# A change to a kernel

A Trainium2 kernel in raw Bass. Each change is traced through the code before it is run; then its result is given, and at the end why.

## The inputs

The reference program's inputs, by name, type and shape:

~~~text
x: float32 [8, 1024, 128]
adj: float32 [8, 1024, 1024]
L0_gnn_eps: float32 [1]
L0_gnn_W1: float32 [128, 256]
L0_gnn_b1: float32 [256]
L0_gnn_W2: float32 [256, 128]
L0_gnn_b2: float32 [128]
L0_ffn_router_w1: float32 [128, 64]
L0_ffn_router_b1: float32 [64]
L0_ffn_router_w2: float32 [64, 6]
L0_ffn_router_b2: float32 [6]
L0_ffn_expert_w1: float32 [6, 128, 128]
L0_ffn_expert_b1: float32 [6, 128]
L0_ffn_expert_w2: float32 [6, 128, 128]
L0_ffn_expert_b2: float32 [6, 128]
L0_ffn_expert_w3: float32 [6, 128, 128]
L0_ffn_expert_b3: float32 [6, 128]
~~~

## The kernel

This version passes the check below.

~~~python
from contextlib import ExitStack
import concourse.bass as bass
from concourse import mybir
F32 = mybir.dt.float32
F32R = mybir.dt.float32r
ALU = mybir.AluOpType
ACT = mybir.ActivationFunctionType
AX = mybir.AxisListType.X
P = 128
TN = 512
KT = TN // P
LN_EPS = 1e-5
SEL = 32
def build(nc, x, adj, eps, W1, b1, W2, b2, rw1, rb1, rw2, rb2, ew1, eb1, ew2, eb2, ew3, eb3, out):
    B, N, D = x.shape
    HID = W1.shape[1]
    NH = HID // P
    RH = rw1.shape[1]
    E = ew1.shape[0]
    HALVES = N // TN
    TILES = B * HALVES
    Q = 4
    MB = N // (Q * 32)
    RB = TN // 32
    QC = N // Q
    assert D == P and HALVES == 2 and RH <= P and E * 4 <= SEL
    ctx = ExitStack()
    with ctx:
        def sb(name, shape, dt=F32):
            return ctx.enter_context(nc.sbuf_tensor(name, shape, dt))
        def sem(name):
            return ctx.enter_context(nc.semaphore(name))
        ident = sb("ident", [P, P])
        eps_eye = sb("eps_eye", [P, Q, 32])
        eps_col = sb("eps_col", [P, 1])
        half_neg = sb("half_neg", [P, MB])
        first = sb("first", [P, E])
        zero_col = sb("zero_col", [P, 1])
        W1_raw = sb("W1_raw", [P, HID])
        W1_hi, W1_lo = sb("W1_hi", [P, HID], F32R), sb("W1_lo", [P, HID], F32R)
        W2_sb = sb("W2_sb", [P, NH, P])
        bias_rows = sb("bias_rows", [32, P])
        bias_cols = sb("bias_cols", [P, 32])
        cols, i = {}, 0
        for name, n in (("b1", NH), ("b2", 1), ("rb1", 1), ("eb1", E), ("eb2", E), ("eb3", E)):
            cols[name] = bias_cols[:, i:i + n], slice(i, i + n)
            i += n
        assert i <= 32
        b1_col, b2_col, rb1_col, eb1_col, eb2_col, eb3_col = (c for c, _ in cols.values())
        rw1_raw = sb("rw1_raw", [P, P])
        rw1_hi, rw1_lo = sb("rw1_hi", [P, P], F32R), sb("rw1_lo", [P, P], F32R)
        rw2_sb = sb("rw2_sb", [P, E])
        rb2_row = sb("rb2_row", [P, E])
        e1_raw = sb("e1_raw", [P, E, P])
        e1_hi, e1_lo = sb("e1_hi", [P, E, P], F32R), sb("e1_lo", [P, E, P], F32R)
        e2_sb = sb("e2_sb", [P, E, P])
        e3_sb = sb("e3_sb", [P, E, P])
        neg_eb2 = sb("neg_eb2", [P, E])
        cT = sb("cT", [P, E])
        cT_hi = sb("cT_hi", [P, E], F32R)
        cT_stack = sb("cT_stack", [P, P])
        c_stack = sb("c_stack", [P, P], F32R)
        diag_step = QC + 32
        raw = sb("raw", [P, 2, RB * QC + MB * 32])
        adjT = sb("adjT", [P, 2, MB, TN])
        x_perm = sb("x_perm", [P, MB, P])
        xn = sb("xn", [P, MB, P])
        x_nat = sb("x_nat", [P, 2, KT, P])
        bn1 = sb("bn1", [P, MB, 6])
        mv1 = sb("mv1", [P, MB, 2])
        ve1 = sb("ve1", [P, MB])
        rstd1 = sb("rstd1", [P, MB])
        hT_hi, hT_lo = sb("hT_hi", [P, TN], F32R), sb("hT_lo", [P, TN], F32R)
        h1T = sb("h1T", [P, NH, TN])
        goT = sb("goT", [P, TN])
        x2 = sb("x2", [P, 2, KT, P])
        bn2 = sb("bn2", [P, KT, 6])
        mv2 = sb("mv2", [P, KT, 2])
        ve2 = sb("ve2", [P, KT])
        rstd2 = sb("rstd2", [P, KT])
        xn2 = sb("xn2", [P, KT, P])
        xT_hi, xT_lo = sb("xT_hi", [P, 2, TN], F32R), sb("xT_lo", [P, 2, TN], F32R)
        rhT = sb("rhT", [P, TN])
        lg, lgd, ex, pr, pr2 = (sb(n, [P, KT, E]) for n in ("lg", "lgd", "ex", "pr", "pr2"))
        tie, top1, top2, g1, g2 = (sb(n, [P, KT, E]) for n in ("tie", "top1", "top2", "g1", "g2"))
        mx, sm, m1, m2, kk, dm, ed, den, w1, w2 = (
            sb(n, [P, KT]) for n in ("mx", "sm", "m1", "m2", "kk", "dm", "ed", "den", "w1", "w2"))
        gate_hi = sb("gate_hi", [P, KT, E], F32R)
        gates = sb("gates", [P, KT, P])
        gT_stack = sb("gT_stack", [P, TN], F32R)
        gT = sb("gT", [SEL, TN])
        gate_row = sb("gate_row", [1, E, TN])
        gate_all = sb("gate_all", [P, E, TN])
        h1e = sb("h1e", [P, 2, TN])
        h2e = sb("h2e", [P, 2, TN])
        accT = sb("accT", [P, TN])
        y = sb("y", [P, 2, KT, P])
        bank = [ctx.enter_context(nc.psum_tensor(f"bank{i}", [P, TN], F32)) for i in range(8)]
        z1, z2, acc = bank[0:2], bank[2:4], bank[4]
        FA, FB, FC = bank[5:8]
        s_w = sem("weights_in")
        s_apart = sem("waits_passed")
        s_ident = sem("identity")
        s_setup = sem("setup_dve")
        s_setup_pe = sem("setup_pe")
        s_ready = sem("constants_ready")
        s_raw = [sem("adj_in_even"), sem("adj_in_odd")]
        s_xp = sem("x_perm_in")
        s_xnat = [sem("x_nat_in_even"), sem("x_nat_in_odd")]
        s_out = [sem("y_out_even"), sem("y_out_odd")]
        s_diag = sem("diagonal_added")
        s_tp = sem("adj_transposed")
        s_ln1 = sem("ln1_steps")
        s_ve1 = sem("var1_ready")
        s_rstd1 = sem("rstd1_ready")
        s_xn = sem("xn_ready")
        s_agg = sem("agg_done")
        s_hhi = sem("h_hi_ready")
        s_hlo = sem("h_lo_ready")
        s_g1 = sem("gin1_done")
        s_h1 = sem("h1_ready")
        s_g2 = sem("gin2_done")
        s_go = sem("gin_out_ready")
        s_tr = sem("gin_out_in_rows")
        s_ln2 = sem("ln2_steps")
        s_ve2 = sem("var2_ready")
        s_rstd2 = sem("rstd2_ready")
        s_xn2 = sem("xn2_ready")
        s_tr2 = sem("xn2_transposed")
        s_xhi = sem("xT_hi_ready")
        s_xlo = sem("xT_lo_ready")
        s_rt = sem("router1_done")
        s_rh = sem("router_hidden_ready")
        s_lg = sem("logits_done")
        s_rs = sem("routing_steps")
        s_ex = sem("exp_done")
        s_gates = sem("gates_ready")
        s_gt = sem("gates_transposed")
        s_gte = sem("gates_copied")
        s_grow = sem("gate_row_in")
        s_gb = sem("gates_broadcast")
        s_z1 = sem("expert1_done")
        s_h1e = sem("expert_h1_ready")
        s_z2 = sem("expert2_done")
        s_h2e = sem("expert_h2_ready")
        s_l3 = sem("expert3_done")
        s_acc = sem("experts_summed")
        s_acce = sem("acc_copied")
        s_ft = sem("acc_in_rows")
        s_fin = sem("y_ready")
        def after(t, ahead):
            b, h = t
            return b + (h + ahead) // 2, (h + ahead) % 2
        def at(t, per_tile, more=0):
            b, h = t
            return b * (2 * per_tile) + (per_tile * h + more)
        def over_tiles(engine, body):
            with engine.Fori(0, B - 1) as b:
                body((b, 0), True, True)
                body((b, 1), True, True)
            body((B - 1, 0), True, False)
            body((B - 1, 1), False, False)
        def wait_apart(engine, semaphore, value):
            engine.wait_ge(semaphore, value)
            engine.sem_inc(s_apart)
        class Steps:
            def __init__(self, engine, semaphore, base):
                self.engine, self.semaphore, self.base, self.n = engine, semaphore, base, 0
            def then(self, instruction, apart=False):
                instruction.then_inc(self.semaphore, 1)
                self.n += 1
                if apart:
                    wait_apart(self.engine, self.semaphore, self.base + self.n)
                else:
                    self.engine.wait_ge(self.semaphore, self.base + self.n)
        WEIGHT_LOADS = 7 + 8
        block = ctx.enter_context(nc.Block())
        @block.sync
        def _(sp):
            def load_adj(t):
                b, h = t
                src = adj[b, h * TN:(h + 1) * TN, :].rearrange("(k i) (q c) -> q i k c", i=32, q=Q)
                for q in range(Q):
                    dst = raw[32 * q:32 * q + 32, h, 0:RB * QC].rearrange("p (k c) -> p k c", c=QC)
                    sp.dma_start(dst, src[q]).then_inc(s_raw[h], 16)
            def load_x_perm(b):
                src = x[b].rearrange("(q m j) d -> q j m d", q=Q, m=MB)
                for q in range(Q):
                    sp.dma_start(x_perm[32 * q:32 * q + 32, :, :], src[q]).then_inc(s_xp, 16)
            def load_x_nat(t):
                b, h = t
                sp.dma_start(x_nat[:, h], x[b, h * TN:(h + 1) * TN, :].rearrange("(k p) d -> p k d", p=P)) \
                    .then_inc(s_xnat[h], 16)
            for h in range(2):
                sp.sem_inc(s_out[h], 16)
            load_x_perm(0)
            load_adj((0, 0))
            loads = [
                (eps_col[:, :], eps.rearrange("(a n) -> a n", a=1).broadcast_to([P, 1])),
                (W1_raw[:, :], W1),
                (W2_sb[:, :, :], W2.rearrange("(c p) n -> p c n", p=P)),
                (rb2_row[:, :], rb2.rearrange("(a n) -> a n", a=1).broadcast_to([P, E])),
                (e1_raw[:, :, :], ew1.rearrange("e d h -> d e h")),
                (e2_sb[:, :, :], ew2.rearrange("e d h -> d e h")),
                (e3_sb[:, :, :], ew3.rearrange("e d h -> d e h")),
            ]
            for dst, src in loads:
                sp.dma_start(dst, src).then_inc(s_w, 16)
            sp.wait_ge(s_setup, 3)
            sp.dma_start(rw1_raw[:, 0:RH], rw1).then_inc(s_w, 16)
            rows = {name: bias_rows[where, :] for name, (_, where) in cols.items()}
            sp.dma_start(rows["b1"], b1.rearrange("(c p) -> c p", p=P)).then_inc(s_w, 16)
            sp.dma_start(rows["b2"], b2.rearrange("(a p) -> a p", a=1)).then_inc(s_w, 16)
            sp.dma_start(rows["rb1"][:, 0:RH], rb1.rearrange("(a p) -> a p", a=1)).then_inc(s_w, 16)
            for name, rows_in in (("eb1", eb1), ("eb2", eb2), ("eb3", eb3)):
                sp.dma_start(rows[name], rows_in).then_inc(s_w, 16)
            sp.dma_start(rw2_sb[0:RH, :], rw2).then_inc(s_w, 16)
            load_x_nat((0, 0))
            load_adj((0, 1))
            load_x_nat((0, 1))
            def tile(t, front, prep):
                b, h = t
                if prep:
                    wait_apart(sp, s_tp, at(t, MB, MB))
                    load_adj(after(t, 2))
                    if h == 0:
                        wait_apart(sp, s_xn, b + 1)
                        load_x_perm(b + 1)
                    wait_apart(sp, s_xn2, at(t, 1, 1))
                    load_x_nat(after(t, 2))
                wait_apart(sp, s_gte, at(t, 2, 2))
                wait_apart(sp, s_gb, at(t, E, 1))
                sp.dma_start(gate_row[0:1, :, :], gT[3 * E:4 * E, :]).then_inc(s_grow, 16)
                wait_apart(sp, s_fin, at(t, 1, 2))
                sp.dma_start(out[b, h * TN:(h + 1) * TN, :].rearrange("(k p) d -> p k d", p=P), y[:, h]) \
                    .then_inc(s_out[h], 16)
            over_tiles(sp, tile)
            for h in range(2):
                sp.wait_ge(s_out[h], 16 * B + 16)
        @block.gpsimd
        def _(pool):
            nc.gpsimd.memset(ident[:, :], 0.0).then_inc(s_ident, 1)
            nc.gpsimd.memset(half_neg[:, :], -0.5).then_inc(s_ident, 1)
            pool.wait_ge(s_ident, 2)
            nc.gpsimd.affine_select(out=ident[:, :], in_=ident[:, :], compare_op=ALU.not_equal, fill=1.0,
                                    base=0, pattern=[[-1, P]], channel_multiplier=1).then_inc(s_ident, 1)
            def add_diagonal(t):
                b, h = t
                pool.wait_ge(s_raw[h], b * (16 * Q) + 16 * Q)
                for q in range(2 * h, 2 * h + 2):
                    at0 = (q - 2 * h) * MB * QC
                    d = raw[:, h, at0:at0 + MB * diag_step].rearrange("p (m f) -> p m f", f=diag_step)[:, :, 0:32]
                    e = eps_eye[:, q, :].unsqueeze(1).broadcast_to([P, MB, 32])
                    nc.gpsimd.tensor_tensor(d, d, e, ALU.add).then_inc(s_diag, 1)
            def rsqrt1(b):
                pool.wait_ge(s_ve1, b + 1)
                nc.gpsimd.tensor_tensor(rstd1[:, :], ve1[:, :], half_neg[:, :], ALU.pow).then_inc(s_rstd1, 1)
            def rsqrt2(t):
                pool.wait_ge(s_ve2, at(t, 1, 1))
                nc.gpsimd.tensor_tensor(rstd2[:, :], ve2[:, :], half_neg[:, 0:KT], ALU.pow).then_inc(s_rstd2, 1)
            pool.sem_inc(s_gb, 1)
            rsqrt1(0)
            pool.wait_ge(s_ready, 1)
            add_diagonal((0, 0))
            add_diagonal((0, 1))
            rsqrt2((0, 0))
            def tile(t, front, prep):
                b, h = t
                pool.wait_ge(s_grow, at(t, 16, 16))
                wait_apart(pool, s_h2e, at(t, E, 1))
                for e in range(E):
                    nc.gpsimd.partition_broadcast(gate_all[:, e, :], gate_row[0:1, e, :], P).then_inc(s_gb, 1)
                if prep:
                    add_diagonal(after(t, 2))
                if front:
                    rsqrt2(after(t, 1))
                if prep and h == 0:
                    rsqrt1(b + 1)
            over_tiles(pool, tile)
        def ln_stats(dve, steps, bn, mv, ve, src, n):
            for k in range(n):
                last = nc.vector.bn_stats(bn[:, k, :], src[:, k, :])
            steps.then(last, apart=True)
            for k in range(n):
                last = nc.vector.bn_aggr(mv[:, k, :], bn[:, k, :])
            steps.then(last)
            return nc.vector.tensor_scalar(ve[:, :], mv[:, :, 1], LN_EPS, None, ALU.add)
        LN_STEPS = 2
        ROUTE_STEPS, ROUTE_LESS_MAX, ROUTE_LESS_TOP = 25, 3, 14
        @block.vector
        def _(dve):
            def split(dst_hi, dst_lo, src):
                nc.vector.tensor_copy(dst_hi, src).then_inc(s_setup, 1)
                split.n += 1
                dve.wait_ge(s_setup, split.n)
                return nc.vector.tensor_tensor(dst_lo, src, dst_hi.bitcast(F32), ALU.subtract)
            dve.sem_inc(s_h2e, 1)
            dve.sem_inc(s_fin, 1)
            nc.vector.memset(rw1_raw[:, :], 0.0).then_inc(s_setup, 1)
            nc.vector.memset(bias_rows[:, :], 0.0).then_inc(s_setup, 1)
            nc.vector.memset(rw2_sb[:, :], 0.0).then_inc(s_setup, 1)
            nc.vector.memset(gates[:, :, :], 0.0).then_inc(s_setup, 1)
            nc.vector.memset(cT_stack[:, :], 0.0).then_inc(s_setup, 1)
            for e in range(E):
                nc.vector.memset(first[:, e:e + 1], float(E - e)).then_inc(s_setup, 1)
            split.n = 5 + E
            def transpose_adj(t, m0, m1):
                b, h = t
                for m in range(m0, m1):
                    if m == 0:
                        dve.wait_ge(s_diag, at(t, 2, 2))
                        if not (isinstance(b, int) and b == 0):
                            dve.wait_ge(s_agg, at(t, 1, -1))
                    src = raw[:, h, 0:RB * QC].rearrange("p (k m j) -> p m k j", m=MB, j=32)[:, m]
                    nc.vector.transpose(adjT[:, h, m, :].rearrange("p (k i) -> p k i", i=32), src) \
                        .then_inc(s_tp, 1)
            def ln1_stats(b):
                dve.wait_ge(s_xp, b * (16 * Q) + 16 * Q)
                steps = Steps(dve, s_ln1, b * LN_STEPS)
                ln_stats(dve, steps, bn1, mv1, ve1, x_perm, MB).then_inc(s_ve1, 1)
            def ln1_norm(b):
                dve.wait_ge(s_rstd1, b + 1)
                if not (isinstance(b, int) and b == 0):
                    dve.wait_ge(s_agg, b * 2)
                for m in range(MB):
                    last = nc.vector.tensor_scalar(xn[:, m, :], x_perm[:, m, :], mv1[:, m, 0:1],
                                                   rstd1[:, m:m + 1], ALU.subtract, ALU.mult)
                last.then_inc(s_xn, 1)
            def h_lo(t):
                dve.wait_ge(s_hhi, at(t, 1, 1))
                nc.vector.tensor_tensor(hT_lo[:, :], FA[:, :], hT_hi[:, :].bitcast(F32), ALU.subtract) \
                    .then_inc(s_hlo, 1)
            def x_lo(t):
                dve.wait_ge(s_xhi, at(t, 1, 1))
                nc.vector.tensor_tensor(xT_lo[:, t[1], :], FC[:, :], xT_hi[:, t[1], :].bitcast(F32),
                                        ALU.subtract).then_inc(s_xlo, 1)
            def residual_and_stats(t):
                b, h = t
                dve.wait_ge(s_tr, at(t, 1, 1))
                dve.wait_ge(s_xnat[h], b * 16 + 16)
                steps = Steps(dve, s_ln2, at(t, LN_STEPS + 1))
                steps.then(nc.vector.tensor_tensor(x2[:, h].rearrange("p k d -> p (k d)"), FB[:, :],
                                                   x_nat[:, h].rearrange("p k d -> p (k d)"), ALU.add))
                ln_stats(dve, steps, bn2, mv2, ve2, x2[:, h], KT).then_inc(s_ve2, 1)
                assert steps.n == LN_STEPS + 1
            def norm2(t):
                h = t[1]
                dve.wait_ge(s_rstd2, at(t, 1, 1))
                for k in range(KT):
                    last = nc.vector.tensor_scalar(xn2[:, k, :], x2[:, h, k, :], mv2[:, k, 0:1],
                                                   rstd2[:, k:k + 1], ALU.subtract, ALU.mult)
                last.then_inc(s_xn2, 1)
            def expert_gate(t, e):
                dve.wait_ge(s_z2, at(t, E, e + 1))
                dve.wait_ge(s_gb, at(t, E, e + 2))
                if e >= 2:
                    dve.wait_ge(s_l3, at(t, E, e - 1))
                nc.vector.scalar_tensor_tensor(out=h2e[:, e % 2, :], in0=z2[e % 2][:, :],
                                               scalar=neg_eb2[:, e:e + 1], in1=gate_all[:, e, :],
                                               op0=ALU.max, op1=ALU.mult).then_inc(s_h2e, 1)
            def finish(t):
                b, h = t
                dve.wait_ge(s_ft, at(t, 1, 1))
                dve.wait_ge(s_out[h], b * 16 + 16)
                nc.vector.tensor_tensor(y[:, h].rearrange("p k d -> p (k d)"), FB[:, :],
                                        x2[:, h].rearrange("p k d -> p (k d)"), ALU.add).then_inc(s_fin, 1)
            def wide(v):
                return v.unsqueeze(2).broadcast_to([P, KT, E])
            def route(t, between=None):
                TT, v = nc.vector.tensor_tensor, nc.vector
                steps = Steps(dve, s_rs, at(t, ROUTE_STEPS))
                dve.wait_ge(s_lg, at(t, 1, 1))
                firsts = first[:, :].unsqueeze(1).broadcast_to([P, KT, E])
                bias = rb2_row[:, :].unsqueeze(1).broadcast_to([P, KT, E])
                steps.then(TT(lg[:, :, :], FB[:, 0:KT * E].rearrange("p (k e) -> p k e", e=E), bias, ALU.add))
                steps.then(v.reduce_max(mx[:, :], lg[:, :, :], AX))
                steps.then(TT(lgd[:, :, :], lg[:, :, :], wide(mx[:, :]), ALU.subtract))
                if between is not None:
                    between()
                dve.wait_ge(s_ex, at(t, 2, 1))
                steps.then(v.reduce_sum(sm[:, :], ex[:, :, :], AX))
                steps.then(v.reciprocal(den[:, :], sm[:, :]))
                steps.then(TT(pr[:, :, :], ex[:, :, :], wide(den[:, :]), ALU.mult))
                steps.then(v.reduce_max(m1[:, :], pr[:, :, :], AX))
                def pick(dst, probs, top):
                    steps.then(TT(tie[:, :, :], probs, wide(top), ALU.is_equal))
                    steps.then(TT(tie[:, :, :], tie[:, :, :], firsts, ALU.mult))
                    steps.then(v.reduce_max(kk[:, :], tie[:, :, :], AX))
                    return TT(dst, tie[:, :, :], wide(kk[:, :]), ALU.is_equal)
                steps.then(pick(top1[:, :, :], pr[:, :, :], m1[:, :]))
                steps.then(v.scalar_tensor_tensor(out=pr2[:, :, :], in0=top1[:, :, :], scalar=-4.0,
                                                  in1=pr[:, :, :], op0=ALU.mult, op1=ALU.add))
                steps.then(v.reduce_max(m2[:, :], pr2[:, :, :], AX))
                steps.then(TT(dm[:, :], m2[:, :], m1[:, :], ALU.subtract))
                steps.then(pick(top2[:, :, :], pr2[:, :, :], m2[:, :]))
                return steps
            def route_end(t, steps):
                TT, v = nc.vector.tensor_tensor, nc.vector
                dve.wait_ge(s_ex, at(t, 2, 2))
                steps.then(v.tensor_scalar(den[:, :], ed[:, :], 1.0, None, ALU.add))
                steps.then(v.reciprocal(w1[:, :], den[:, :]))
                steps.then(TT(w2[:, :], ed[:, :], w1[:, :], ALU.mult))
                steps.then(TT(g1[:, :, :], top1[:, :, :], wide(w1[:, :]), ALU.mult))
                steps.then(TT(g2[:, :, :], top2[:, :, :], wide(w2[:, :]), ALU.mult))
                steps.then(TT(gates[:, :, 3 * E:4 * E], g1[:, :, :], g2[:, :, :], ALU.add))
                steps.then(v.tensor_copy(gate_hi[:, :, :], gates[:, :, 3 * E:4 * E]))
                v.tensor_copy(gates[:, :, 0:E], gate_hi[:, :, :].bitcast(F32))
                v.tensor_copy(gates[:, :, 2 * E:3 * E], gate_hi[:, :, :].bitcast(F32))
                TT(gates[:, :, E:2 * E], gates[:, :, 3 * E:4 * E], gate_hi[:, :, :].bitcast(F32),
                   ALU.subtract).then_inc(s_gates, 1)
                assert steps.n == ROUTE_STEPS, steps.n
            ln1_stats(0)
            dve.wait_ge(s_w, 16 * WEIGHT_LOADS)
            dve.wait_ge(s_setup, split.n)
            dve.wait_ge(s_ident, 3)
            nc.vector.tensor_scalar(eps_col[:, :], eps_col[:, :], 1.0, None, ALU.add).then_inc(s_setup, 1)
            split.n += 1
            dve.wait_ge(s_setup, split.n)
            nc.vector.tensor_scalar(eps_eye[:, :, :].rearrange("p q j -> p (q j)"), ident[:, :], eps_col[:, 0:1], None, ALU.mult) \
                .then_inc(s_ready, 1)
            ln1_norm(0)
            dve.wait_ge(s_setup_pe, 1)
            nc.vector.tensor_copy(bias_cols[:, :], FC[:, 0:32]).then_inc(s_setup, 1)
            split.n += 1
            dve.wait_ge(s_setup, split.n)
            nc.vector.tensor_scalar(neg_eb2[:, :], eb2_col, -1.0, None, ALU.mult).then_inc(s_ready, 1)
            split(W1_hi[:, :], W1_lo[:, :], W1_raw[:, :])
            split(rw1_hi[:, :], rw1_lo[:, :], rw1_raw[:, :])
            split(e1_hi[:, :, :], e1_lo[:, :, :], e1_raw[:, :, :])
            dve.wait_ge(s_setup_pe, 2)
            nc.vector.tensor_tensor(cT[:, :], FC[:, 0:E], eb3_col, ALU.add).then_inc(s_setup, 1)
            split.n += 1
            dve.wait_ge(s_setup, split.n)
            split(cT_hi[:, :], cT_stack[:, 2 * E:3 * E], cT[:, :])
            nc.vector.tensor_copy(cT_stack[:, 0:E], cT_hi[:, :].bitcast(F32))
            nc.vector.tensor_copy(cT_stack[:, E:2 * E], cT_hi[:, :].bitcast(F32)).then_inc(s_ready, 1)
            dve.wait_ge(s_setup_pe, 3)
            nc.vector.tensor_copy(c_stack[:, :], FC[:, 0:P]).then_inc(s_ready, 1)
            transpose_adj((0, 0), 0, MB)
            h_lo((0, 0))
            transpose_adj((0, 1), 0, MB)
            residual_and_stats((0, 0))
            norm2((0, 0))
            x_lo((0, 0))
            route_end((0, 0), route((0, 0)))
            def tile(t, front, prep):
                b, h = t
                f, p2 = after(t, 1), after(t, 2)
                if front:
                    h_lo(f)
                expert_gate(t, 0)
                if prep:
                    transpose_adj(p2, 0, 2)
                expert_gate(t, 1)
                if prep:
                    transpose_adj(p2, 2, 3)
                expert_gate(t, 2)
                if prep:
                    transpose_adj(p2, 3, 4)
                if front:
                    residual_and_stats(f)
                expert_gate(t, 3)
                if front:
                    norm2(f)
                if prep:
                    transpose_adj(p2, 4, 5)
                expert_gate(t, 4)
                if prep:
                    if h == 0:
                        ln1_stats(b + 1)
                    transpose_adj(p2, 5, 6)
                if front:
                    x_lo(f)
                expert_gate(t, 5)
                if prep:
                    if h == 0:
                        ln1_norm(b + 1)
                    transpose_adj(p2, 6, MB)
                if front:
                    steps = route(f, lambda: finish(t))
                    route_end(f, steps)
                else:
                    finish(t)
            over_tiles(dve, tile)
        @block.scalar
        def _(act):
            def h_hi(t):
                act.wait_ge(s_agg, at(t, 1, 1))
                nc.scalar.activation(hT_hi[:, :], FA[:, :], ACT.Copy).then_inc(s_hhi, 1)
            def h1(t):
                for c in range(NH):
                    act.wait_ge(s_g1, at(t, NH, c + 1))
                    nc.scalar.activation(h1T[:, c, :], (FB, FC)[c][:, :], ACT.Relu, bias=b1_col[:, c:c + 1]) \
                        .then_inc(s_h1, 1)
            def gin_out(t):
                act.wait_ge(s_g2, at(t, 1, 1))
                nc.scalar.activation(goT[:, :], FA[:, :], ACT.Identity, bias=b2_col[:, 0:1]).then_inc(s_go, 1)
            def x_hi(t):
                act.wait_ge(s_tr2, at(t, 1, 1))
                nc.scalar.activation(xT_hi[:, t[1], :], FC[:, :], ACT.Copy).then_inc(s_xhi, 1)
            def router_hidden(t):
                act.wait_ge(s_rt, at(t, 1, 1))
                nc.scalar.activation(rhT[:, :], FA[:, :], ACT.Relu, bias=rb1_col[:, 0:1]).then_inc(s_rh, 1)
            def exps(t):
                act.wait_ge(s_rs, at(t, ROUTE_STEPS, ROUTE_LESS_MAX))
                nc.scalar.activation(ex[:, :, :], lgd[:, :, :], ACT.Exp).then_inc(s_ex, 1)
                act.wait_ge(s_rs, at(t, ROUTE_STEPS, ROUTE_LESS_TOP))
                nc.scalar.activation(ed[:, :], dm[:, :], ACT.Exp).then_inc(s_ex, 1)
            def copy_gates(t):
                act.wait_ge(s_gt, at(t, 1, 1))
                nc.scalar.activation(gT_stack[:, :], FC[:, :], ACT.Copy).then_inc(s_gte, 1)
                act.wait_ge(s_gb, at(t, E, 1))
                nc.scalar.activation(gT[:, :], FC[0:SEL, :], ACT.Copy).then_inc(s_gte, 1)
            def expert_h1(t, e):
                act.wait_ge(s_z1, at(t, E, e + 1))
                if e >= 2:
                    act.wait_ge(s_z2, at(t, E, e - 1))
                nc.scalar.activation(h1e[:, e % 2, :], z1[e % 2][:, :], ACT.Relu, bias=eb1_col[:, e:e + 1]) \
                    .then_inc(s_h1e, 1)
            def copy_acc(t):
                act.wait_ge(s_acc, at(t, 1, 1))
                nc.scalar.activation(accT[:, :], acc[:, :], ACT.Copy).then_inc(s_acce, 1)
            act.wait_ge(s_ready, 2)
            h_hi((0, 0))
            h1((0, 0))
            gin_out((0, 0))
            x_hi((0, 0))
            router_hidden((0, 0))
            exps((0, 0))
            expert_h1((0, 0), 0)
            def tile(t, front, prep):
                f = after(t, 1)
                copy_gates(t)
                if front:
                    h_hi(f)
                expert_h1(t, 1)
                if front:
                    h1(f)
                expert_h1(t, 2)
                if front:
                    gin_out(f)
                expert_h1(t, 3)
                expert_h1(t, 4)
                expert_h1(t, 5)
                if front:
                    x_hi(f)
                    router_hidden(f)
                copy_acc(t)
                if front:
                    exps(f)
                    expert_h1(f, 0)
            over_tiles(act, tile)
        @block.tensor
        def _(pe):
            mm = nc.tensor.matmul
            def three_pass(dst, w_hi, w_lo, m_hi, m_lo):
                mm(dst, w_lo, m_hi, start=True, stop=False)
                mm(dst, w_hi, m_lo, start=False, stop=False)
                return mm(dst, w_hi, m_hi, start=False, stop=True)
            def aggregate(t, m0, m1):
                b, h = t
                if m0 == 0 and h == 0:
                    pe.wait_ge(s_xn, b + 1)
                for m in range(m0, m1):
                    pe.wait_ge(s_tp, at(t, MB, m + 1))
                    last = mm(FA[:, :], xn[:, m, :], adjT[:, h, m, :], start=(m == 0), stop=(m == MB - 1))
                if m1 == MB:
                    last.then_inc(s_agg, 1)
            def gin1(t):
                pe.wait_ge(s_hlo, at(t, 1, 1))
                for c in range(NH):
                    w = slice(c * P, (c + 1) * P)
                    three_pass((FB, FC)[c][:, :], W1_hi[:, w], W1_lo[:, w], hT_hi[:, :], hT_lo[:, :]) \
                        .then_inc(s_g1, 1)
            def gin2(t):
                for c in range(NH):
                    pe.wait_ge(s_h1, at(t, NH, c + 1))
                    last = mm(FA[:, :], W2_sb[:, c, :], h1T[:, c, :], start=(c == 0), stop=(c == NH - 1))
                last.then_inc(s_g2, 1)
            def transposes(dst, src):
                for k in range(KT):
                    last = nc.tensor.transpose(dst[:, k * P:(k + 1) * P], src(k), ident[:, :])
                return last
            def gin_out_rows(t):
                pe.wait_ge(s_go, at(t, 1, 1))
                transposes(FB, lambda k: goT[:, k * P:(k + 1) * P]).then_inc(s_tr, 1)
            def xn2_transposed(t):
                pe.wait_ge(s_xn2, at(t, 1, 1))
                transposes(FC, lambda k: xn2[:, k, :]).then_inc(s_tr2, 1)
            def router1(t):
                h = t[1]
                pe.wait_ge(s_xlo, at(t, 1, 1))
                three_pass(FA[:, :], rw1_hi[:, :], rw1_lo[:, :], xT_hi[:, h, :], xT_lo[:, h, :]).then_inc(s_rt, 1)
            def logits(t):
                pe.wait_ge(s_rh, at(t, 1, 1))
                for k in range(KT):
                    last = mm(FB[:, k * E:(k + 1) * E], rhT[:, k * P:(k + 1) * P], rw2_sb[:, :],
                              start=True, stop=True)
                last.then_inc(s_lg, 1)
            def gates_transposed(t):
                pe.wait_ge(s_gates, at(t, 1, 1))
                transposes(FC, lambda k: gates[:, k, :]).then_inc(s_gt, 1)
            def expert1(t, e):
                h = t[1]
                if e >= 2:
                    pe.wait_ge(s_h1e, at(t, E, e - 1))
                three_pass(z1[e % 2][:, :], e1_hi[:, e, :], e1_lo[:, e, :], xT_hi[:, h, :], xT_lo[:, h, :]) \
                    .then_inc(s_z1, 1)
            def expert2(t, e):
                pe.wait_ge(s_h1e, at(t, E, e + 1))
                if e >= 2:
                    pe.wait_ge(s_h2e, at(t, E, e))
                mm(z2[e % 2][:, :], e2_sb[:, e, :], h1e[:, e % 2, :], start=True, stop=True).then_inc(s_z2, 1)
            def expert3(t, e):
                pe.wait_ge(s_h2e, at(t, E, e + 2))
                mm(acc[:, :], e3_sb[:, e, :], h2e[:, e % 2, :], start=(e == 0), stop=False).then_inc(s_l3, 1)
            def expert_biases(t):
                pe.wait_ge(s_gte, at(t, 2, 1))
                mm(acc[:, :], c_stack[:, :], gT_stack[:, :], start=False, stop=True).then_inc(s_acc, 1)
            def acc_rows(t):
                pe.wait_ge(s_acce, at(t, 1, 1))
                transposes(FB, lambda k: accT[:, k * P:(k + 1) * P]).then_inc(s_ft, 1)
            pe.wait_ge(s_ident, 3)
            pe.wait_ge(s_w, 16 * WEIGHT_LOADS)
            nc.tensor.transpose(FC[:, 0:32], bias_rows[:, :], ident[0:32, 0:32]).then_inc(s_setup_pe, 1)
            pe.wait_ge(s_ready, 2)
            for e in range(E):
                last = mm(FC[:, e:e + 1], e3_sb[:, e, :], eb2_col[:, e:e + 1], start=True, stop=True)
            last.then_inc(s_setup_pe, 1)
            pe.wait_ge(s_ready, 3)
            nc.tensor.transpose(FC[:, 0:P], cT_stack[:, :], ident[:, :]).then_inc(s_setup_pe, 1)
            aggregate((0, 0), 0, MB)
            pe.wait_ge(s_ready, 4)
            gin1((0, 0))
            gin2((0, 0))
            gin_out_rows((0, 0))
            xn2_transposed((0, 0))
            router1((0, 0))
            logits((0, 0))
            expert1((0, 0), 0)
            def tile(t, front, prep):
                f = after(t, 1)
                if front:
                    aggregate(f, 0, 6)
                gates_transposed(t)
                if front:
                    aggregate(f, 6, MB)
                expert1(t, 1)
                expert2(t, 0)
                if front:
                    pe.wait_ge(s_fin, at(t, 1, 1))
                    pe.wait_ge(s_gte, at(t, 2, 2))
                    gin1(f)
                expert1(t, 2)
                expert2(t, 1)
                expert3(t, 0)
                if front:
                    gin2(f)
                expert1(t, 3)
                expert2(t, 2)
                expert3(t, 1)
                if front:
                    gin_out_rows(f)
                expert1(t, 4)
                expert2(t, 3)
                expert3(t, 2)
                expert1(t, 5)
                expert2(t, 4)
                expert3(t, 3)
                if front:
                    xn2_transposed(f)
                expert2(t, 5)
                expert3(t, 4)
                if front:
                    router1(f)
                expert3(t, 5)
                expert_biases(t)
                if front:
                    logits(f)
                    expert1(f, 0)
                    pe.wait_ge(s_rs, at(f, ROUTE_STEPS, 1))
                acc_rows(t)
            over_tiles(pe, tile)
_INS = ["x", "adj", "L0_gnn_eps", "L0_gnn_W1", "L0_gnn_b1", "L0_gnn_W2", "L0_gnn_b2",
        "L0_ffn_router_w1", "L0_ffn_router_b1", "L0_ffn_router_w2", "L0_ffn_router_b2",
        "L0_ffn_expert_w1", "L0_ffn_expert_b1", "L0_ffn_expert_w2", "L0_ffn_expert_b2",
        "L0_ffn_expert_w3", "L0_ffn_expert_b3"]
def kernel(**inputs):
    import numpy as np
    import concourse.bacc as bacc
    from concourse.bass_utils import run_bass_kernel_spmd
    nc = bacc.Bacc("TRN2", target_bir_lowering=False, num_devices=1)
    arrays, args = {}, []
    for name in _INS:
        a = np.ascontiguousarray(inputs[name])
        arrays[name] = a
        args.append(nc.dram_tensor(name, a.shape, mybir.dt.from_np(a.dtype), kind="ExternalInput").ap())
    y = nc.dram_tensor("y_out", arrays["x"].shape, F32, kind="ExternalOutput").ap()
    build(nc, *args, y)
    r = run_bass_kernel_spmd(nc, [arrays], core_ids=[0])
    return r.results[0]["y_out"]
~~~

## The check

Each version is built for the chip and then run in the instruction-level simulator with its race detector on. The run must end, and the outputs must be finite and agree with the reference within bounds. A version can fail by a data race, a semaphore race, a deadlock, NaN or inf, wrong values, a read of memory that it has not written, or a refusal by the build. The simulator fills memory that was never written with NaN and refuses most reads of bytes that still belong to an earlier tile.

## Change 1, to the kernel above

~~~diff
--- before.py
+++ after.py
@@ -26,6 +26,7 @@
     assert D == P and HALVES == 2 and RH <= P and E * 4 <= SEL
     ctx = ExitStack()
     with ctx:
+        RING = 4
         def sb(name, shape, dt=F32):
             return ctx.enter_context(nc.sbuf_tensor(name, shape, dt))
         def sem(name):
@@ -36,7 +37,6 @@
         half_neg = sb("half_neg", [P, MB])
         first = sb("first", [P, E])
         zero_col = sb("zero_col", [P, 1])
-        W1_raw = sb("W1_raw", [P, HID])
         W1_hi, W1_lo = sb("W1_hi", [P, HID], F32R), sb("W1_lo", [P, HID], F32R)
         W2_sb = sb("W2_sb", [P, NH, P])
         bias_rows = sb("bias_rows", [32, P])
@@ -47,11 +47,9 @@
             i += n
         assert i <= 32
         b1_col, b2_col, rb1_col, eb1_col, eb2_col, eb3_col = (c for c, _ in cols.values())
-        rw1_raw = sb("rw1_raw", [P, P])
         rw1_hi, rw1_lo = sb("rw1_hi", [P, P], F32R), sb("rw1_lo", [P, P], F32R)
         rw2_sb = sb("rw2_sb", [P, E])
         rb2_row = sb("rb2_row", [P, E])
-        e1_raw = sb("e1_raw", [P, E, P])
         e1_hi, e1_lo = sb("e1_hi", [P, E, P], F32R), sb("e1_lo", [P, E, P], F32R)
         e2_sb = sb("e2_sb", [P, E, P])
         e3_sb = sb("e3_sb", [P, E, P])
@@ -62,9 +60,10 @@
         c_stack = sb("c_stack", [P, P], F32R)
         diag_step = QC + 32
         raw = sb("raw", [P, 2, RB * QC + MB * 32])
-        adjT = sb("adjT", [P, 2, MB, TN])
+        adjT = sb("adjT", [P, RING, TN])
+        adj_hi, adj_lo = sb("adj_hi", [P, 2, MB, TN], F32R), sb("adj_lo", [P, 2, MB, TN], F32R)
         x_perm = sb("x_perm", [P, MB, P])
-        xn = sb("xn", [P, MB, P])
+        xn_hi, xn_lo = sb("xn_hi", [P, MB, P], F32R), sb("xn_lo", [P, MB, P], F32R)
         x_nat = sb("x_nat", [P, 2, KT, P])
         bn1 = sb("bn1", [P, MB, 6])
         mv1 = sb("mv1", [P, MB, 2])
@@ -89,8 +88,10 @@
         gates = sb("gates", [P, KT, P])
         gT_stack = sb("gT_stack", [P, TN], F32R)
         gT = sb("gT", [SEL, TN])
-        gate_row = sb("gate_row", [1, E, TN])
+        gate_row = sb("gate_row", [P, 2, TN])
         gate_all = sb("gate_all", [P, E, TN])
+        e1_raw = gate_all[:, 0:2, :].rearrange("p e n -> p (e n)")[:, 0:E * P].rearrange("p (e h) -> p e h", e=E)
+        W1_raw, rw1_raw = gate_all[:, 2, 0:HID], gate_all[:, 3, 0:P]
         h1e = sb("h1e", [P, 2, TN])
         h2e = sb("h2e", [P, 2, TN])
         accT = sb("accT", [P, TN])
@@ -114,6 +115,8 @@
         s_ve1 = sem("var1_ready")
         s_rstd1 = sem("rstd1_ready")
         s_xn = sem("xn_ready")
+        s_adjhi = sem("adj_hi_ready")
+        s_adjlo = sem("adj_lo_ready")
         s_agg = sem("agg_done")
         s_hhi = sem("h_hi_ready")
         s_hlo = sem("h_lo_ready")
@@ -154,6 +157,8 @@
         def at(t, per_tile, more=0):
             b, h = t
             return b * (2 * per_tile) + (per_tile * h + more)
+        def in_first_graph(t):
+            return isinstance(t[0], int) and t[0] == 0
         def over_tiles(engine, body):
             with engine.Fori(0, B - 1) as b:
                 body((b, 0), True, True)
@@ -197,10 +202,10 @@
             load_adj((0, 0))
             loads = [
                 (eps_col[:, :], eps.rearrange("(a n) -> a n", a=1).broadcast_to([P, 1])),
-                (W1_raw[:, :], W1),
+                (W1_raw, W1),
                 (W2_sb[:, :, :], W2.rearrange("(c p) n -> p c n", p=P)),
                 (rb2_row[:, :], rb2.rearrange("(a n) -> a n", a=1).broadcast_to([P, E])),
-                (e1_raw[:, :, :], ew1.rearrange("e d h -> d e h")),
+                (e1_raw, ew1.rearrange("e d h -> d e h")),
                 (e2_sb[:, :, :], ew2.rearrange("e d h -> d e h")),
                 (e3_sb[:, :, :], ew3.rearrange("e d h -> d e h")),
             ]
@@ -230,7 +235,8 @@
                     load_x_nat(after(t, 2))
                 wait_apart(sp, s_gte, at(t, 2, 2))
                 wait_apart(sp, s_gb, at(t, E, 1))
-                sp.dma_start(gate_row[0:1, :, :], gT[3 * E:4 * E, :]).then_inc(s_grow, 16)
+                sp.dma_start(gate_row[0:P:32, 0, :], gT[3 * E:3 * E + 4, :]).then_inc(s_grow, 16)
+                sp.dma_start(gate_row[0:32 * (E - 4):32, 1, :], gT[3 * E + 4:4 * E, :]).then_inc(s_grow, 16)
                 wait_apart(sp, s_fin, at(t, 1, 2))
                 sp.dma_start(out[b, h * TN:(h + 1) * TN, :].rearrange("(k p) d -> p k d", p=P), y[:, h]) \
                     .then_inc(s_out[h], 16)
@@ -258,24 +264,37 @@
             def rsqrt2(t):
                 pool.wait_ge(s_ve2, at(t, 1, 1))
                 nc.gpsimd.tensor_tensor(rstd2[:, :], ve2[:, :], half_neg[:, 0:KT], ALU.pow).then_inc(s_rstd2, 1)
+            def adj_low(t, m0, m1):
+                for m in range(m0, m1):
+                    pool.wait_ge(s_adjhi, at(t, MB, m + 1))
+                    nc.gpsimd.tensor_tensor(adj_lo[:, t[1], m, :], adjT[:, m % RING, :],
+                                            adj_hi[:, t[1], m, :].bitcast(F32), ALU.subtract).then_inc(s_adjlo, 1)
             pool.sem_inc(s_gb, 1)
+            pool.sem_inc(s_adjlo, 1)
             rsqrt1(0)
             pool.wait_ge(s_ready, 1)
             add_diagonal((0, 0))
+            adj_low((0, 0), 0, MB)
             add_diagonal((0, 1))
+            adj_low((0, 1), 0, MB)
             rsqrt2((0, 0))
             def tile(t, front, prep):
                 b, h = t
-                pool.wait_ge(s_grow, at(t, 16, 16))
+                pool.wait_ge(s_grow, at(t, 32, 32))
                 wait_apart(pool, s_h2e, at(t, E, 1))
                 for e in range(E):
-                    nc.gpsimd.partition_broadcast(gate_all[:, e, :], gate_row[0:1, e, :], P).then_inc(s_gb, 1)
+                    row = gate_row[32 * (e % 4):32 * (e % 4) + 1, :, :]
+                    nc.gpsimd.partition_broadcast(gate_all[:, e, :], row[0:1, e // 4, :], P).then_inc(s_gb, 1)
                 if prep:
                     add_diagonal(after(t, 2))
+                    adj_low(after(t, 2), 0, 3)
                 if front:
                     rsqrt2(after(t, 1))
-                if prep and h == 0:
-                    rsqrt1(b + 1)
+                if prep:
+                    adj_low(after(t, 2), 3, 5)
+                    if h == 0:
+                        rsqrt1(b + 1)
+                    adj_low(after(t, 2), 5, MB)
             over_tiles(pool, tile)
         def ln_stats(dve, steps, bn, mv, ve, src, n):
             for k in range(n):
@@ -285,7 +304,7 @@
                 last = nc.vector.bn_aggr(mv[:, k, :], bn[:, k, :])
             steps.then(last)
             return nc.vector.tensor_scalar(ve[:, :], mv[:, :, 1], LN_EPS, None, ALU.add)
-        LN_STEPS = 2
+        LN_STEPS, LN1_STEPS = 2, 4
         ROUTE_STEPS, ROUTE_LESS_MAX, ROUTE_LESS_TOP = 25, 3, 14
         @block.vector
         def _(dve):
@@ -296,7 +315,7 @@
                 return nc.vector.tensor_tensor(dst_lo, src, dst_hi.bitcast(F32), ALU.subtract)
             dve.sem_inc(s_h2e, 1)
             dve.sem_inc(s_fin, 1)
-            nc.vector.memset(rw1_raw[:, :], 0.0).then_inc(s_setup, 1)
+            nc.vector.memset(rw1_raw, 0.0).then_inc(s_setup, 1)
             nc.vector.memset(bias_rows[:, :], 0.0).then_inc(s_setup, 1)
             nc.vector.memset(rw2_sb[:, :], 0.0).then_inc(s_setup, 1)
             nc.vector.memset(gates[:, :, :], 0.0).then_inc(s_setup, 1)
@@ -309,23 +328,29 @@
                 for m in range(m0, m1):
                     if m == 0:
                         dve.wait_ge(s_diag, at(t, 2, 2))
-                        if not (isinstance(b, int) and b == 0):
-                            dve.wait_ge(s_agg, at(t, 1, -1))
+                    if m >= RING or h == 1 or not in_first_graph(t):
+                        dve.wait_ge(s_adjlo, at(t, MB, m + 2 - RING))
                     src = raw[:, h, 0:RB * QC].rearrange("p (k m j) -> p m k j", m=MB, j=32)[:, m]
-                    nc.vector.transpose(adjT[:, h, m, :].rearrange("p (k i) -> p k i", i=32), src) \
+                    nc.vector.transpose(adjT[:, m % RING, :].rearrange("p (k i) -> p k i", i=32), src) \
                         .then_inc(s_tp, 1)
             def ln1_stats(b):
                 dve.wait_ge(s_xp, b * (16 * Q) + 16 * Q)
-                steps = Steps(dve, s_ln1, b * LN_STEPS)
+                steps = Steps(dve, s_ln1, b * LN1_STEPS)
                 ln_stats(dve, steps, bn1, mv1, ve1, x_perm, MB).then_inc(s_ve1, 1)
             def ln1_norm(b):
                 dve.wait_ge(s_rstd1, b + 1)
-                if not (isinstance(b, int) and b == 0):
+                if not in_first_graph((b, 0)):
                     dve.wait_ge(s_agg, b * 2)
                 for m in range(MB):
-                    last = nc.vector.tensor_scalar(xn[:, m, :], x_perm[:, m, :], mv1[:, m, 0:1],
+                    last = nc.vector.tensor_scalar(x_perm[:, m, :], x_perm[:, m, :], mv1[:, m, 0:1],
                                                    rstd1[:, m:m + 1], ALU.subtract, ALU.mult)
-                last.then_inc(s_xn, 1)
+                flat = "p m d -> p (m d)"
+                steps = Steps(dve, s_ln1, b * LN1_STEPS + LN_STEPS)
+                steps.then(last)
+                steps.then(nc.vector.tensor_copy(xn_hi[:, :, :].rearrange(flat), x_perm[:, :, :].rearrange(flat)))
+                nc.vector.tensor_tensor(xn_lo[:, :, :].rearrange(flat), x_perm[:, :, :].rearrange(flat),
+                                        xn_hi[:, :, :].rearrange(flat).bitcast(F32), ALU.subtract) \
+                    .then_inc(s_xn, 1)
             def h_lo(t):
                 dve.wait_ge(s_hhi, at(t, 1, 1))
                 nc.vector.tensor_tensor(hT_lo[:, :], FA[:, :], hT_hi[:, :].bitcast(F32), ALU.subtract) \
@@ -424,9 +449,9 @@
             split.n += 1
             dve.wait_ge(s_setup, split.n)
             nc.vector.tensor_scalar(neg_eb2[:, :], eb2_col, -1.0, None, ALU.mult).then_inc(s_ready, 1)
-            split(W1_hi[:, :], W1_lo[:, :], W1_raw[:, :])
-            split(rw1_hi[:, :], rw1_lo[:, :], rw1_raw[:, :])
-            split(e1_hi[:, :, :], e1_lo[:, :, :], e1_raw[:, :, :])
+            split(W1_hi[:, :], W1_lo[:, :], W1_raw)
+            split(rw1_hi[:, :], rw1_lo[:, :], rw1_raw)
+            split(e1_hi[:, :, :], e1_lo[:, :, :], e1_raw)
             dve.wait_ge(s_setup_pe, 2)
             nc.vector.tensor_tensor(cT[:, :], FC[:, 0:E], eb3_col, ALU.add).then_inc(s_setup, 1)
             split.n += 1
@@ -484,6 +509,13 @@
             over_tiles(dve, tile)
         @block.scalar
         def _(act):
+            def adj_high(t, m0, m1):
+                b, h = t
+                for m in range(m0, m1):
+                    if m == 0 and not in_first_graph(t):
+                        act.wait_ge(s_agg, at(t, 1, -1))
+                    act.wait_ge(s_tp, at(t, MB, m + 1))
+                    nc.scalar.activation(adj_hi[:, h, m, :], adjT[:, m % RING, :], ACT.Copy).then_inc(s_adjhi, 1)
             def h_hi(t):
                 act.wait_ge(s_agg, at(t, 1, 1))
                 nc.scalar.activation(hT_hi[:, :], FA[:, :], ACT.Copy).then_inc(s_hhi, 1)
@@ -520,28 +552,38 @@
             def copy_acc(t):
                 act.wait_ge(s_acc, at(t, 1, 1))
                 nc.scalar.activation(accT[:, :], acc[:, :], ACT.Copy).then_inc(s_acce, 1)
+            adj_high((0, 0), 0, MB)
             act.wait_ge(s_ready, 2)
             h_hi((0, 0))
             h1((0, 0))
             gin_out((0, 0))
             x_hi((0, 0))
+            adj_high((0, 1), 0, MB)
             router_hidden((0, 0))
             exps((0, 0))
             expert_h1((0, 0), 0)
             def tile(t, front, prep):
-                f = after(t, 1)
+                f, p2 = after(t, 1), after(t, 2)
                 copy_gates(t)
                 if front:
                     h_hi(f)
                 expert_h1(t, 1)
                 if front:
                     h1(f)
+                if prep:
+                    adj_high(p2, 0, 2)
                 expert_h1(t, 2)
                 if front:
                     gin_out(f)
+                if prep:
+                    adj_high(p2, 2, 4)
                 expert_h1(t, 3)
                 expert_h1(t, 4)
+                if prep:
+                    adj_high(p2, 4, 6)
                 expert_h1(t, 5)
+                if prep:
+                    adj_high(p2, 6, MB)
                 if front:
                     x_hi(f)
                     router_hidden(f)
@@ -553,17 +595,18 @@
         @block.tensor
         def _(pe):
             mm = nc.tensor.matmul
-            def three_pass(dst, w_hi, w_lo, m_hi, m_lo):
-                mm(dst, w_lo, m_hi, start=True, stop=False)
+            def three_pass(dst, w_hi, w_lo, m_hi, m_lo, start=True, stop=True):
+                mm(dst, w_lo, m_hi, start=start, stop=False)
                 mm(dst, w_hi, m_lo, start=False, stop=False)
-                return mm(dst, w_hi, m_hi, start=False, stop=True)
+                return mm(dst, w_hi, m_hi, start=False, stop=stop)
             def aggregate(t, m0, m1):
                 b, h = t
                 if m0 == 0 and h == 0:
                     pe.wait_ge(s_xn, b + 1)
                 for m in range(m0, m1):
-                    pe.wait_ge(s_tp, at(t, MB, m + 1))
-                    last = mm(FA[:, :], xn[:, m, :], adjT[:, h, m, :], start=(m == 0), stop=(m == MB - 1))
+                    pe.wait_ge(s_adjlo, at(t, MB, m + 2))
+                    last = three_pass(FA[:, :], xn_hi[:, m, :], xn_lo[:, m, :], adj_hi[:, h, m, :],
+                                      adj_lo[:, h, m, :], start=(m == 0), stop=(m == MB - 1))
                 if m1 == MB:
                     last.then_inc(s_agg, 1)
             def gin1(t):
@@ -641,10 +684,10 @@
             def tile(t, front, prep):
                 f = after(t, 1)
                 if front:
-                    aggregate(f, 0, 6)
+                    aggregate(f, 0, 5)
                 gates_transposed(t)
                 if front:
-                    aggregate(f, 6, MB)
+                    aggregate(f, 5, MB)
                 expert1(t, 1)
                 expert2(t, 0)
                 if front:
~~~

### Trace

1. Hunks in order.
- `RING = 4`. `W1_raw`, `rw1_raw` and `e1_raw` lose their tensors and become views of `gate_all`.
- `adjT` shrinks to `[P, RING, TN]`. `adj_hi`/`adj_lo` and `xn_hi`/`xn_lo` are new F32R tensors.
- `gate_row` becomes `[P, 2, TN]`.
- Semaphores `s_adjhi` and `s_adjlo` and helper `in_first_graph` are added.
- SP: views as load targets; two gate-row DMAs, 32 on `s_grow` per tile.
- Pool: `adj_low`, an initial `sem_inc(s_adjlo, 1)`, a new prologue and tile order.
- DVE: `transpose_adj` waits on `s_adjlo` instead of `s_agg`; `ln1_norm` works in place and splits; `LN1_STEPS` is 4.
- ACT: `adj_high` in prologue and tile.
- PE: `three_pass` gains start/stop, `aggregate` uses it, and its cut moves from 6 to 5.

2. Space. The code implies NH=2 (`(FB, FC)[c]`), N=1024, MB=8, RB=16, QC=256, and E=6 from `expert_gate(t, 5)`. Bytes per partition:
- Constants and weights up to `c_stack`: 19256.
- `raw` 34816, `adjT` 8192, `adj_hi`/`adj_lo` 65536, `x_perm` 4096, `xn_hi`/`xn_lo` 8192, `x_nat` 4096, LN1 statistics 320; running total 144504.
- `hT` pair 4096, `h1T` 4096, `goT` 2048, `x2` 4096, LN2 statistics 160, `xn2` 2048, `xT` pair 8192, `rhT` 2048; total 171288.
- Routing small tensors 1216, `gates` 2048, `gT_stack` 2048, `gT` 2048, `gate_row` 4096, `gate_all` 12288, `h1e`/`h2e` 8192, `accT` 2048, `y` 4096; total 209368.
The Trainium skill's SBUF page leaves about 208 KiB. That leaves more than 3000, so it fits.

3. Do the aliased raw weights collide? `e1_raw` covers the first 768 of 1024 words in slots 0 and 1, `W1_raw` 256 words of slot 2, `rw1_raw` 128 of slot 3: disjoint. The memset of `rw1_raw` precedes its DMA by `sp.wait_ge(s_setup, 3)`. The first `partition_broadcast` into `gate_all` comes after `s_grow`, which depends on the gates, which DVE computes after every `split`. Nothing collides there.

4. Gate rows: `gT[3E:3E+4]` goes to partitions 0, 32, 64, 96 of slot 0, and two rows go to partitions 0 and 32 of slot 1. Broadcast `e` reads partition `32*(e%4)`, slot `e//4`. For e=5 that is partition 32, slot 1: written. Two DMAs add 32, and Pool waits for the full `at(t, 32, 32)`, so no partial count is trusted.

5. Ring arithmetic. Global block g writes slot g%4 and must follow the low part of g-4. With the initial 1, that completion makes `s_adjlo` = g-2, which is `at(t, MB, m + 2 - RING)`. `adj_low` itself follows `s_adjhi`, so the ACT read is covered too. `aggregate` waits m+2 = 1 + (m+1). The counts agree.

6. Reuse of `adj_hi[h]`: `act.wait_ge(s_agg, at(t, 1, -1))` demands the aggregate of tile t-2. Pool's `adj_lo` write inherits this through `s_adjhi`. The removed DVE wait on `s_agg` guarded the old full-size buffer and is replaced by the ring wait.

7. LN1: two statistics steps plus `steps.then(last)` and the copy make 4 = `LN1_STEPS`. `s_xn` now follows the last read of `x_perm`, so SP's reload is ordered.

8. Prologue, tile (0,0). DVE transposes blocks 0 to 3 without a ring wait, then m=4 waits `s_adjlo >= 2`. ACT's first work is `adj_high((0, 0), 0, MB)`, needing only `s_tp`; Pool follows `add_diagonal((0, 0))` with `adj_low`. All eight blocks flow and `s_adjlo` reaches 9. PE's aggregate m=7 waits 9, and `s_agg` becomes 1. ACT does `h_hi`, DVE does `h_lo`.

9. Prologue, tile (0,1). DVE's next line is `transpose_adj((0, 1), 0, MB)`, unchanged in position. Pool has done `add_diagonal((0, 1))`, so `s_diag` reaches 4. Waits: m=0 needs 8+0-2=6, m=1 7, m=2 8, m=3 9: all met. m=4 needs 10. The tenth increment is Pool's `adj_low((0, 1), ...)` with m=0, which waits `s_adjhi >= 9`. That is ACT's first copy in `adj_high((0, 1), 0, MB)`.

10. Can ACT reach that copy? Its order is `h_hi`, `h1`, `gin_out`, `x_hi((0, 0))`, then `adj_high((0, 1), 0, MB)`. The first three complete: GIN on PE needs `s_hlo`, `s_h1` and `s_ready` 4, all available. `x_hi` waits `s_tr2 >= 1`. PE posts it in `xn2_transposed((0, 0))`, after `pe.wait_ge(s_xn2, 1)`. `s_xn2` comes from DVE's `norm2((0, 0))`, which stands after both `transpose_adj((0, 1), 0, MB)` and `residual_and_stats((0, 0))`. DVE is held at m=4.

11. Does another path break the circle? `s_adjlo` has only the initial 1 and Pool's in-order increments. Pool also places `rsqrt2((0, 0))` after `adj_low((0, 1), 0, MB)`, so `norm2` would be unreachable from that side as well. `s_tr2` has no initial increment. The cycle is closed: DVE m=4 → Pool low block → ACT high block → ACT `x_hi` → PE transpose → DVE `norm2`. A ring of 4 cannot hold the eight transposes that DVE issues before `norm2`.

12. Remaining places. In the tile body `adj_high` pieces sit before `x_hi(f)`, and `adj_low` 0 to 3 before `rsqrt2`, so the steady order is interleaved differently; it is never reached. `three_pass` keeps one start on m=0 in bank FA, which is sound. No unordered access shows in the part executed before the stop.

13. Forecast: the build's space and operands look acceptable, and the run should stop in the prologue on every schedule, with DVE waiting for `s_adjlo >= 10` and ACT for `s_tr2 >= 1`. The certain fault met first is a deadlock.

Verdict before the run: it deadlocks (chance of passing: 3 in 100).

### Result

The version deadlocked.

~~~text
DeadlockException: Deadlock detected!
simulate(): machine quiescent with 65 timeline(s) still parked — deadlock:
  core 0 I-1297: parked on SemWait { wait: SyncWait { sync_type: semaphore, id: 133, ant_name: Some("xn2_transposed"), wait_mode: sem_ge_imm, wait_value: Some(1), wait_reg: None }, receive_overhead_ns: 8 }
  core 0 I-144: parked on SemWait { wait: SyncWait { sync_type: semaphore, id: 132, ant_name: Some("xn2_ready"), wait_mode: sem_ge_reg, wait_value: None, wait_reg: Some("SP_tmp_141") }, receive_overhead_ns: 0 }
[cut]
~~~

## Trying a fix

Step 10 found it: the cut message's `xn2_transposed`, `wait_value: Some(1)`, is ACT's `x_hi((0, 0))`, ahead of `adj_high((0, 1), 0, MB)`. The tile repeats the slip: `adj_high(p2, 6, MB)` precedes `x_hi(f)`, yet DVE's `x_lo(f)` precedes `transpose_adj(p2, 6, MB)`. Both ACT orders need changing.

~~~diff
--- before.py
+++ after.py
@@ -558,6 +558,6 @@
             h1((0, 0))
             gin_out((0, 0))
+            adj_high((0, 1), 0, MB)
             x_hi((0, 0))
-            adj_high((0, 1), 0, MB)
             router_hidden((0, 0))
             exps((0, 0))
@@ -583,9 +583,9 @@
                     adj_high(p2, 4, 6)
                 expert_h1(t, 5)
-                if prep:
-                    adj_high(p2, 6, MB)
                 if front:
                     x_hi(f)
                     router_hidden(f)
+                if prep:
+                    adj_high(p2, 6, MB)
                 copy_acc(t)
                 if front:
~~~

In the prologue ACT now feeds Pool all eight blocks before it needs `norm2`. In the tile `x_hi(f)` releases `x_lo(f)`, and the last two transposes then reach ACT before `copy_acc`. Block order, semaphore counts and space stay the same. A walk through all five engine orders finds no further circle. The remaining risk is a fault in the aliases, the in-place normalisation or the values, which the early stop hid. Chance of passing: 87 in 100.

The patched version failed with a data race.

~~~text
RaceCondition: Serialization hazard (Pool instruction with Q7 core 0 reading SBUF partitions 32-47 then Pool instruction with Q7 core 2 reading SBUF partitions 32-47): the earlier instruction is Pool instruction #37 and engine Pool is only synchronized with Pool instructions through #30 when the current instruction issues; two Q7 cores both reading, or both writing, the same 16 SBUF partitions at the same time can corrupt data and hang the Pool engine (seen on trn2 hardware). Make the Pool engine wait for the earlier instruction's completion before it issues the current one.
Earlier instruction:
I-311 :  PL PartitionBroadcast out=[dt.float32@gate_all_set+2560:[[3072, 128], [1, 512]]] in=[dt.float32@gate_row_set+33280:[[1024, 1], [1, 512]]] isa_opcode=240 verify=True op_name=PartitionBroadcast _channels=128  update:S[gates_broadcast]++1
Current instruction:
[cut]
~~~

### A second try, on top of the first

The run shows the deadlock gone and a fault that it hid. The printed input offset 33280 is 32 * 1024 + 512, partition 32 slot 1, so the earlier instruction is the broadcast of gate 5. There core 0 reads partitions 32-47, which belong to core 2 in a full-width Pool instruction. The current one is cut; likely the first `tensor_tensor` of `add_diagonal`. The strided `gate_row` set this off. Its converse also stands: `adj_low(after(t, 2), 5, MB)` may still run when the next tile broadcasts, because PE's `aggregate(f, 0, 5)` orders only blocks 0 to 4 before `gates_transposed`. Pool therefore needs its own completions on both sides: `s_adjlo` before the broadcasts and `s_gb` after them. Returning six rows to partition 0 would need 8192 more bytes, against little more than 3000 free.

~~~diff
--- before.py
+++ after.py
@@ -281,4 +281,6 @@
             def tile(t, front, prep):
                 b, h = t
+                if front:
+                    wait_apart(pool, s_adjlo, at(after(t, 1), MB, MB + 1))
                 pool.wait_ge(s_grow, at(t, 32, 32))
                 wait_apart(pool, s_h2e, at(t, E, 1))
@@ -286,4 +288,5 @@
                     row = gate_row[32 * (e % 4):32 * (e % 4) + 1, :, :]
                     nc.gpsimd.partition_broadcast(gate_all[:, e, :], row[0:1, e // 4, :], P).then_inc(s_gb, 1)
+                wait_apart(pool, s_gb, at(t, E, E + 1))
                 if prep:
                     add_diagonal(after(t, 2))
~~~

At the first tile `s_adjlo` must reach 17, which is 1 plus the sixteen prologue blocks; each later tile adds eight. After six broadcasts `s_gb` is `at(t, E, E + 1)`. Both counts come from earlier Pool work, so neither wait can close a circle. The last tile skips the first wait; the previous `rsqrt2` is already ordered through `norm2` and the gates. A hidden race elsewhere or a wrong value remains possible. Chance of passing: 85 in 100.

The patched version passed the check.

The run confirms that the build, the orders and the values pass together; no run tested the two new waits apart, and the patched version was not run on a chip. The message reports the side after the broadcasts; the need for the wait before them is read from the code. "Both ACT orders need changing" is too strong for the prologue: by the code, moving DVE's last four transposes of tile (0, 1) behind `norm2((0, 0))` and all of Pool's low parts of that tile behind `rsqrt2((0, 0))` would also do (not run). The `tensor_tensor` named as current was a guess.

## Why change 1 failed

The first rule comes from the code: four slots, in-order streams, and a wait whose increment lies behind itself. Before the change `adjT` held all blocks and DVE had no ring wait, so a burst of eight transposes could run ahead. A chip would hang too (not run); the Trainium skill's page on debugging hangs names unsatisfiable semaphore waits as a cause.

The second rule is the tool message's: two Q7 cores must not both read, or both write, the same 16 partitions at the same time. Cores are counted from the operand's start partition, and program order on Pool does not keep them apart. Before the change `gate_row` was one row on partition 0, so core 0 read its own partitions in the broadcasts as in the full-width instructions.

The trace in hindsight. The deadlock was reached. Steps 9 to 11 decided it, with the wait for 10 and the circle through `s_tr2`. The byte total 209368 recounts correctly.

Step 12 left the second circle, in the prep tile, unworked. The patched version lacks it: ACT copies blocks 6 and 7 after `x_hi(f)` and `router_hidden(f)`.

Step 4 checked that the gate rows were written and counted, but not which Q7 core reads partitions 32, 64 and 96. The race came from there, once the deadlock was gone.

To carry over. When a full-size buffer becomes a ring shorter than one producer burst, check that every consumer in the chain can free a slot without waiting for work the producer issues after the burst. Check this in the prologue and in the loop body separately. When a Pool operand moves to another start partition, check which core now touches it, and whether a wait orders Pool's neighbouring work on both sides, either on Pool's own completion or on one that follows from it through other engines.
